# Attention phase: later schedule for the value products, the normalisation of y and the turn of x

A Trainium2 kernel in raw Bass, reviewed for correctness before it was run.

## The reference

~~~python
import numpy as np
import jax
import jax.numpy as jnp
def _softmax(x, axis=-1):
    return jax.nn.softmax(x, axis=axis)
def _gelu(x):
    return jax.nn.gelu(x, approximate=True)
def _silu(x):
    return jax.nn.silu(x)
def _sigmoid(x):
    return jax.nn.sigmoid(x)
def _layernorm(x, axis=-1, eps=1e-05):
    m = jnp.mean(x, axis=axis, keepdims=True)
    v = jnp.var(x, axis=axis, keepdims=True)
    return (x - m) / jnp.sqrt(v + eps)
def _scatter_add(tgt, idx, src, axis=0):
    return tgt.at[idx].add(src)
def _segment_sum(src, seg, n):
    return jax.ops.segment_sum(src, seg, n)
kernel_name = 'mk_macaron_d1_jaxref_r4_7d5bcb'
def setup_inputs(seed: int=0):
    np.random.seed(seed)
    _w = jnp.asarray
    def _L0_attn_setup():
        import jax, jax.numpy as jnp
        import numpy as np
        LOCAL_RADIUS = 127
        TOKENS_PER_BLOCK = 16
        NEG = -1000000000.0
        def _concat_3_blocks(x):
            p = jnp.pad(x, [(0, 0), (1, 1), (0, 0), (0, 0), (0, 0)])
            return jnp.concatenate([p[:, :-2], p[:, 1:-1], p[:, 2:]], axis=2)
        def _softmax_with_extra_logit(x, axis=-1):
            m = jnp.maximum(jax.lax.stop_gradient(x.max(axis, keepdims=True)), 0)
            unnorm = jnp.exp(x - m)
            denom = unnorm.sum(axis, keepdims=True) + jnp.exp(-m)
            return unnorm / denom
        key = jax.random.key(seed)
        ks = jax.random.split(key, 5)
        B, L, D, H, dh = (2, 1024, 256, 16, 64)
        return {'x': jax.random.normal(ks[0], (B, L, D), jnp.float32), 'Wq': jax.random.normal(ks[1], (D, H, dh), jnp.float32) * 0.02, 'Wk': jax.random.normal(ks[2], (D, H, dh), jnp.float32) * 0.02, 'Wv': jax.random.normal(ks[3], (D, H, dh), jnp.float32) * 0.02, 'Wo': jax.random.normal(ks[4], (H, dh, D), jnp.float32) * 0.02}
    _L0_attn_in = _L0_attn_setup()
    def _L0_ffn_setup():
        import jax, jax.numpy as jnp
        import numpy as np
        EPS = 1e-08
        def _ternary_linear(x, w):
            alpha = jnp.mean(jnp.abs(w))
            w_t = jnp.sign(w) * (jnp.abs(w) > 0.5 * alpha).astype(w.dtype)
            w_q = w + jax.lax.stop_gradient(w_t - w)
            d = x.shape[-1]
            rms = jnp.sqrt(jnp.sum(x * x, axis=-1, keepdims=True)) / jnp.sqrt(jnp.asarray(d, x.dtype))
            x_norm = x / (rms + EPS)
            return jnp.einsum('bsd,fd->bsf', x_norm, w_q)
        key = jax.random.key(seed)
        k1, k2, k3 = jax.random.split(key, 3)
        d_model, d_ff = (256, 1024)
        B, S = (4, 1024)
        x = jax.random.normal(k1, (B, S, d_model), dtype=jnp.float32)
        w_up = jax.random.normal(k2, (d_ff, d_model), dtype=jnp.float32) * 0.02
        w_down = jax.random.normal(k3, (d_model, d_ff), dtype=jnp.float32) * 0.02
        return {'x': x, 'w_up': w_up, 'w_down': w_down}
    _L0_ffn_in = _L0_ffn_setup()
    _d = {'L0_attn_x': _L0_attn_in['x'], 'L0_attn_Wq': _L0_attn_in['Wq'], 'L0_attn_Wk': _L0_attn_in['Wk'], 'L0_attn_Wv': _L0_attn_in['Wv'], 'L0_attn_Wo': _L0_attn_in['Wo'], 'L0_ffn_w_up': _L0_ffn_in['w_up'], 'L0_ffn_w_down': _L0_ffn_in['w_down']}
    _x0 = _d['L0_attn_x']
    _d['L0_attn_x'] = jax.random.normal(jax.random.fold_in(jax.random.key(seed), 1), (4, 2048, 256), dtype=_x0.dtype)
    del _x0
    return _d
def reference(L0_attn_x, L0_attn_Wq, L0_attn_Wk, L0_attn_Wv, L0_attn_Wo, L0_ffn_w_up, L0_ffn_w_down):
    def _L0_attn_ref(x, Wq, Wk, Wv, Wo):
        import jax, jax.numpy as jnp
        import numpy as np
        LOCAL_RADIUS = 127
        TOKENS_PER_BLOCK = 16
        NEG = -1000000000.0
        def _concat_3_blocks(x):
            p = jnp.pad(x, [(0, 0), (1, 1), (0, 0), (0, 0), (0, 0)])
            return jnp.concatenate([p[:, :-2], p[:, 1:-1], p[:, 2:]], axis=2)
        def _softmax_with_extra_logit(x, axis=-1):
            m = jnp.maximum(jax.lax.stop_gradient(x.max(axis, keepdims=True)), 0)
            unnorm = jnp.exp(x - m)
            denom = unnorm.sum(axis, keepdims=True) + jnp.exp(-m)
            return unnorm / denom
        B, L, D = x.shape
        H, dh = (Wq.shape[1], Wq.shape[2])
        bl = LOCAL_RADIUS + 1
        nb = L // bl
        G = L // TOKENS_PER_BLOCK
        q = jnp.einsum('bld,dhk->blhk', x, Wq) / jnp.sqrt(jnp.asarray(dh, x.dtype))
        k = jnp.einsum('bld,dhk->blhk', x, Wk)
        v = jnp.einsum('bld,dhk->blhk', x, Wv)
        block_ids = jnp.arange(L) // TOKENS_PER_BLOCK
        one_hot = jax.nn.one_hot(block_ids, G, dtype=x.dtype)
        g = jnp.einsum('bld,lg->bgd', x, one_hot)
        side_k = jnp.einsum('bgd,dhk->bghk', g, Wk)
        side_v = jnp.einsum('bgd,dhk->bghk', g, Wv)
        qb = q.reshape(B, nb, bl, H, dh)
        kb = _concat_3_blocks(k.reshape(B, nb, bl, H, dh))
        vb = _concat_3_blocks(v.reshape(B, nb, bl, H, dh))
        k_cat = jnp.concatenate([kb, jnp.broadcast_to(side_k[:, None], (B, nb, G, H, dh))], axis=2)
        v_cat = jnp.concatenate([vb, jnp.broadcast_to(side_v[:, None], (B, nb, G, H, dh))], axis=2)
        logits = jnp.einsum('bnqhd,bnkhd->bnhqk', qb, k_cat)
        q_idx = jnp.arange(bl)[:, None]
        k_idx = jnp.arange(3 * bl)[None, :]
        rel = k_idx - bl - q_idx
        b_idx = jnp.arange(nb)[:, None, None]
        k_pos = (b_idx - 1) * bl + k_idx
        valid = (jnp.abs(rel) <= LOCAL_RADIUS) & (k_pos >= 0) & (k_pos < L)
        local_bias = jnp.where(valid, 0.0, NEG).astype(logits.dtype)
        side_bias = jnp.zeros((nb, bl, G), logits.dtype)
        bias = jnp.concatenate([local_bias, side_bias], axis=-1)
        logits = logits + bias[None, :, None]
        probs = _softmax_with_extra_logit(logits, axis=-1)
        y = jnp.einsum('bnhqk,bnkhd->bnqhd', probs, v_cat)
        y = y.reshape(B, L, H, dh)
        return jnp.einsum('blhk,hkd->bld', y, Wo)
    def _L0_ffn_ref(x, w_up, w_down):
        import jax, jax.numpy as jnp
        import numpy as np
        EPS = 1e-08
        def _ternary_linear(x, w):
            alpha = jnp.mean(jnp.abs(w))
            w_t = jnp.sign(w) * (jnp.abs(w) > 0.5 * alpha).astype(w.dtype)
            w_q = w + jax.lax.stop_gradient(w_t - w)
            d = x.shape[-1]
            rms = jnp.sqrt(jnp.sum(x * x, axis=-1, keepdims=True)) / jnp.sqrt(jnp.asarray(d, x.dtype))
            x_norm = x / (rms + EPS)
            return jnp.einsum('bsd,fd->bsf', x_norm, w_q)
        h = jax.nn.gelu(_ternary_linear(x, w_up), approximate=False)
        return _ternary_linear(h, w_down)
    x = L0_attn_x
    x = x + 0.5 * _L0_ffn_ref(_layernorm(x, axis=-1), L0_ffn_w_up, L0_ffn_w_down)
    x = x + _L0_attn_ref(_layernorm(x, axis=-1), L0_attn_Wq, L0_attn_Wk, L0_attn_Wv, L0_attn_Wo)
    x = x + 0.5 * _L0_ffn_ref(_layernorm(x, axis=-1), L0_ffn_w_up, L0_ffn_w_down)
    return x
_drawn_inputs = setup_inputs
def setup_inputs(seed=0):
    import zlib
    import numpy as np
    out = dict(_drawn_inputs(seed))
    spreads = {}
    factors = {'L0_attn_Wq': 2.959, 'L0_attn_Wk': 3.139}
    for name, (base, spread) in spreads.items():
        noise = np.random.default_rng([zlib.crc32(name.encode()), seed]).standard_normal(out[name].shape)
        drawn = base * np.exp(spread * noise) if base else spread * noise
        out[name] = jnp.asarray(drawn.astype(out[name].dtype))
    for name, factor in factors.items():
        out[name] = (out[name] * factor).astype(out[name].dtype)
    return out
~~~

## The kernel before

This version passed the check below.

Parts that the change does not touch are left out, as marked.

~~~python
import concourse.bass as bass
import numpy as np
from concourse import mybir
from contextlib import ExitStack
F32 = mybir.dt.float32
F16 = mybir.dt.float16
BF16 = mybir.dt.bfloat16
I32 = mybir.dt.int32
U16 = mybir.dt.uint16
ALU = mybir.AluOpType
ACT = mybir.ActivationFunctionType
AX_X = mybir.AxisListType.X
AX_XY = mybir.AxisListType.XY
P = 128
D = 256
KD = D // P
FF = 1024
NF = FF // P
H, DH = 16, 64
HD = H * DH
NPAIR = H // 2
BATCH, SEQ = 4, 2048
NBLK = BATCH * SEQ // P
BLK_PER_BATCH = SEQ // P
TB = 4
TOK = TB * P
NTILE = NBLK // TB
GROUP = 16
GPB = P // GROUP
LN_EPS = 1e-5
RMS_EPS = 1e-8
NEG = -1.0e30
FRONT, BEHIND = 1, 3
HI, LO = 0, 1
INNER, FIRST, LAST = 0, 1, 2
LEFT, SIDE_TILE, OWN, RIGHT = range(4)
PRELOADED = 2
class Persistent:
    def __init__(self, nc, ctx):
        def sb(name, shape, dt):
            return ctx.enter_context(nc.sbuf_tensor(name, shape, dt))
# ... lines 42 to 60 left out
def ffn_phase(nc, w, x_in=None, out=None):
    first = x_in is not None
    tag = "a" if first else "c"
    LAG, RING_H = 3, 4
    with ExitStack() as ctx:
        def sb(name, shape, dt):
            return ctx.enter_context(nc.sbuf_tensor(f"{name}_{tag}", shape, dt))
        def psum(name, shape, dt=F32):
            return ctx.enter_context(nc.psum_tensor(f"{name}_{tag}", shape, dt))
        def sem(name):
            return ctx.enter_context(nc.semaphore(f"{name}_{tag}"))
# ... lines 72 to 146 left out
        STEPS = range(NBLK + (9 if first else 4))
        CHUNK, CHUNKS, CHUNKS_FROM = 256, KD * HD // 256, 12
# ... lines 149 to 507 left out
                    for j in range(4):
                        m = (4 * n + j) % 16
                        if n < 4:
                            k, f = divmod(m, NF)
                            src = tern_up[:, f, k * P:(k + 1) * P]
                        else:
                            f, k = divmod(m, KD)
                            src = tern_down[:, k, f * P:(f + 1) * P]
                        last = nc.tensor.transpose(weight_bank(n)[:, j * P:(j + 1) * P], src, w.ident16[:])
                    last.then_inc(turn_done, 1)
            def turn_maxima():
                pe.wait_ge(wmax_ready, 9)
                nc.tensor.transpose(g_bank[0:4, 0:P], wmax[:], w.ident32[:]).then_inc(wmax_turned, 1)
            def spread_powers():
                pe.wait_ge(diagonal_ready, 1)
                nc.tensor.matmul(g_bank[:, P:P + 4], ones4[:], diagonal[:], start=True, stop=True).then_inc(pow2_spread, 1)
            if first:
                turn_weights()
            turn(0)
            turn(1)
            for n in STEPS:
                t, i = divmod(n, TB)
                if n < NBLK:
                    up(n)
                if 0 <= n - LAG < NBLK:
                    down(n - LAG)
                if i >= 2 and t + 1 < NTILE:
                    turn(2 * (t + 1) + i - 2)
                if first and n == 8:
                    turn_maxima()
                if first and n == 9:
                    spread_powers()
                if first and i >= 2 and 2 <= t < NTILE + 2:
                    side(2 * (t - 2) + i - 2)
        @block.scalar
        def _(act):
            def x_hi(p):
                act.wait_ge(turned, p + 1)
                if p >= 2:
                    act.wait_ge(up_done, 2 * p - 2)
                nc.scalar.activation(xt[HI][p % 2][:], xT_ps[:], ACT.Copy).then_inc(xhi_ready, 1)
            def second_high(p):
                act.wait_ge(xn2_ready, 2 * p + 2)
                if p >= 2:
                    act.wait_ge(side_done, p - 1)
                nc.scalar.activation(xn2_parts[HI][p % 2], xn2[p % 2], ACT.Copy).then_inc(xn2hi_ready, 1)
            def hidden(n):
                act.wait_ge(up_done, n + 1)
                if n >= 2:
                    act.wait_ge(hlo_ready, n - 1)
                nc.scalar.activation(h[n % 2], h_ps[n % 2][:], ACT.Gelu).then_inc(gelu_done, 1)
                act.wait_ge(gelu_done, n + 1)
                if n >= RING_H:
                    act.wait_ge(h_turned[HI][n % RING_H], 16 * (n // RING_H))
                nc.scalar.activation(h_parts[HI][n % RING_H], h[n % 2], ACT.Copy).then_inc(hhi_ready, 1)
                t, c = divmod(n, TB)
                if n >= 1:
                    act.wait_ge(sq_done, n)
                nc.scalar.activation(squares, h[n % 2], ACT.Square, scale=2.0 * FF ** -0.5,
                                     accum_out=ms[t % 2][:, c:c + 1]).then_inc(sq_done, 1)
            def ternary_weights():
                up = w.w_up[:].rearrange("p k f -> p (k f)")
                down = w.w_down[:].rearrange("p f d -> p (f d)")
                for n in range(8):
                    act.wait_ge(turn_done, n + 1)
                    dst = (up if n < 4 else down)[:, (n % 4) * 512:(n % 4 + 1) * 512]
                    nc.scalar.activation(dst, weight_bank(n), ACT.Copy).then_inc(turn_copied, 1)
            def weight_high(m, c):
                if m == 0 and c == 0:
                    act.wait_ge(inv2_ready, 1)
                nc.scalar.activation(split_weight(m, HI, c), raw[m][:, c * CHUNK:(c + 1) * CHUNK], ACT.Copy,
                                     scale=inv2[:, m:m + 1]).then_inc(high_ready, 1)
            if first:
                ternary_weights()
            x_hi(0)
            x_hi(1)
            for n in STEPS:
                t, i = divmod(n, TB)
                if n < NBLK:
                    hidden(n)
                if i >= 2 and t + 1 < NTILE:
                    x_hi(2 * (t + 1) + i - 2)
                if first and i in (1, 2) and 2 <= t < NTILE + 2:
                    second_high(2 * (t - 2) + i - 1)
                if chunk_of(n):
                    weight_high(*chunk_of(n))
def attention_phase(nc, w):
    V1, Q0, XTR, Q1, YT1, K0, OUTP, K1, YT0, V0 = PLAIN = range(10)
    SK0, SK1, SV0, SV1 = range(10, 14)
    FIRST_ORDER = [SK1, V1, Q0, XTR, Q1, SV1, YT1, K0, OUTP, K1, YT0, V0]
    LAST_ORDER = [V1, Q0, XTR, Q1, YT1, K0, SK0, OUTP, K1, YT0, V0, SV0]
    BANK_OF = {V1: 0, Q0: 1, Q1: 0, K0: 0, OUTP: 1, K1: 0, V0: 1, SK1: 1, SV1: 1, SK0: 0, SV0: 0}
    SIDE_LAST, RIGHT_FIRST, OWN_FIRST = ORDERS = ((LEFT, OWN, RIGHT, SIDE_TILE), (RIGHT, LEFT, OWN, SIDE_TILE),
                                                  (OWN, RIGHT, LEFT, SIDE_TILE))
    MASK_OF = {SIDE_LAST: 0, RIGHT_FIRST: 4, OWN_FIRST: 3}
    PIECES = [[(V1, 0)], [(V1, 1)], [(Q0, 0)], [(Q0, 1)], [(XTR, 0), (Q1, 0)], [(Q1, 1)], [(OUTP, 0)], [(OUTP, 1), (YT1, 0)],
              [(K0, 0)], [(K0, 1)], [(OUTP, 2)], [(OUTP, 3)], [(K1, 0)], [(K1, 1)],
              [(YT0, 0), (V0, 0)], [(V0, 1)]]
    XTR_SLOT = 4
    FIRST_SIDE = {0: SK1, 5: SV1}
    LAST_SIDE = {10: SK0, 15: SV0}
    TURNS = (XTR, YT1, YT0)
    KEYS, QUERIES, VALUES = (K0, K1, SK0, SK1), (Q0, Q1), (V0, V1, SV0, SV1)
    SECOND = (K1, Q1, V1, SK1, SV1, YT1)
    N_PIECES = {k: 1 if k in TURNS else 4 if k == OUTP else 2 for k in range(14)}
    NI = len(PLAIN)
    RING = 4
    SIDE = RING
    U = RING * H
    ROUNDS = BLK_PER_BATCH // RING
    STATS_SLOT, NORM_SLOT = 6, 14
    SCORE_AHEAD, EXP_AHEAD, SPLIT_AHEAD, TURN_AHEAD, PV_LAG = 4, 3, 2, 1, 3
    NBUF = 4
    NPARTS = 6
    CLEARED = 4
    CAST_BY_DVE = 3
    PRE = [(XTR, 0), (Q0, 0), (K0, 0), (XTR, 1), (SK0, 0), (K0, 1), (V0, 0), (V0, 1), (K1, 0), (K1, 1), (Q1, 0),
           (V1, 0), (SV0, 0)]
    FIRST_SCORES = 6
    PRE_ORDER = [kind for kind, _ in PRE]
    PRE_ITEMS = len(PRE)
    with ExitStack() as ctx:
        def sb(name, shape, dt):
            return ctx.enter_context(nc.sbuf_tensor(name, shape, dt))
        def psum(name, shape, dt=F32):
            return ctx.enter_context(nc.psum_tensor(name, shape, dt))
        def sem(name):
            return ctx.enter_context(nc.semaphore(name))
        stats = sb("b_stats", [P, 6], F32)
        mv = sb("b_mean_var", [P, 2], F32)
        var_eps = sb("b_var_eps", [P, 1], F32)
        minus_half = sb("b_minus_half", [P, 1], F32)
        rstd = sb("b_rstd", [P, 1], F32)
        xn = sb("b_x_normed", [P, D], F32)
        xt = [sb(f"b_xT{n}", [P, KD, 2, P], F16) for n in range(2)]
        qs = sb("q_parts", [P, 2, 2, HD], F16)
        kr = sb("k_parts", [P, RING + 1, 2, HD], F16)
        vr = sb("v_parts", [P, RING + 1, 2, HD], F16)
        probs = [sb(f"probs{n}", [P, 4 * P], F32) for n in range(NBUF)]
        parts_of = [sb(f"probs_split{n}", [P, 2, 4 * P], F16) for n in range(NPARTS)]
        pt = [sb(f"probsT{n}", [P, 2 * 4, P], F16) for n in range(NPARTS)]
        bias = sb("minus_max", [P, 2, H], F32)
        sums = sb("prob_sums", [P, 2, H], F32)
        extra = sb("extra_logit", [P, 2, H], F32)
        denom = sb("denominator", [P, H // 2], F32)
        rden = sb("inv_denominator", [P, H // 2], F32)
        y = sb("y", [P, HD // 2], F32)
        yt = sb("yT_parts", [P, 2, NPAIR, P], F16)
        score_ps = [psum(f"score_ps{n}", [P, 4 * P]) for n in range(NBUF)]
        y_ps = [psum(f"y_ps{n}", [P, HD // 2]) for n in range(2)]
        item_ps = [psum(f"item_ps{n}", [P, 4 * P]) for n in range(2)]
        class Events:
            def __init__(self, name, ahead=0):
                self.sem, self.ahead = sem(name), ahead
            def wait(self, eng, n):
                eng.wait_ge(self.sem, n + 1 + self.ahead)
        scores_done = Events("scores_done", 1)
        max_done = Events("max_done")
        exp_done = Events("exp_done")
        phi_done = [sem(f"phi_done{n}") for n in range(4)]
        plo_done = Events("plo_done", NBUF)
        pv_done = Events("pv_done", NPARTS + 1)
        turned = [sem(f"turned_back{n}") for n in range(NPARTS)]
        extra_done = Events("extra_done", 1)
        denom_done = Events("denom_done", 1)
        y_done = Events("y_done", 2)
        item_done = sem("item_done")
        hi_done = sem("hi_done")
        lo_done = sem("lo_done")
        var_done, rstd_done, xn_done = sem("b_var_done"), sem("b_rstd_done"), sem("b_xn_done")
        dve_step, cleared, half_set = sem("b_dve_step"), sem("b_cleared"), sem("half_set")
        y_cleared = sem("y_cleared")
        block = ctx.enter_context(nc.Block())
        class At:
            def __init__(self, b, i):
                self.first, self.last = (isinstance(i, int) and i == 0), (isinstance(i, int) and i == ROUNDS - 1)
                self.round = b * ROUNDS + i
                self.heads = self.round * U
                self.quarters = self.round * (U // 4)
                self.halves = self.round * (2 * RING)
                self.blocks = self.round * RING
                sides = b * 4 + (0 if self.first else 2)
                self.items = self.round * (NI * RING) + (sides + PRE_ITEMS)
                self.his = self.round * ((NI - 1) * RING) + (sides + PRE_ITEMS)
                self.orders = [PLAIN] * RING
                if self.first:
                    self.orders = [FIRST_ORDER] + [PLAIN] * (RING - 1)
                if self.last:
                    self.orders = [PLAIN] * (RING - 1) + [LAST_ORDER]
            def offset(self, j, kind):
                if j < 0:
                    return PLAIN.index(kind) - NI
                return sum(len(o) for o in self.orders[:j]) + self.orders[j].index(kind)
            def item(self, j, kind):
                return self.items + self.offset(j, kind)
            def hi(self, j, kind):
                outputs = j + (kind in self.orders[j][self.orders[j].index(OUTP):]) if j >= 0 else 0
                return self.his + (self.offset(j, kind) - outputs)
            def before(self, j):
                return self.items + sum(len(o) for o in self.orders[:j])
            def place(self, j, kind):
                if kind in TURNS:
                    return y_ps[int(kind != YT0)], None
                prefix = LAST_ORDER if self.first else [*PLAIN]
                order = [*prefix, *(k for o in self.orders for k in o)]
                at = len(prefix) + self.offset(j, kind)
                same = [n for n in range(at) if order[n] not in TURNS and BANK_OF[order[n]] == BANK_OF[kind]]
# ... lines 715 to 721 left out
        def pre_bank(index):
            return y_ps[0] if PRE_ORDER[index] == XTR else \
                item_ps[(sum(k not in TURNS for k in PRE_ORDER[index:]) - 1) % 2]
        def side_item(at, j, h):
# ... lines 726 to 730 left out
        def finished(at, j, h):
            side = side_item(at, j, h)
            return [(j, k) for k, piece in PIECES[h] if piece == N_PIECES[k] - 1] + ([(j, side)] if side else [])
        def due(at, u):
            j, h = divmod(u, H)
# ... lines 736 to 783 left out
        def _(sp):
# ... lines 785 to 788 left out
            def body(at, b):
                for u in range(U):
                    turn_probs(at, u + TURN_AHEAD)
            for v in range(TURN_AHEAD):
                turn_probs(At(0, 0), v)
            batches(sp, body)
            end = End()
            for v in range(TURN_AHEAD - NPARTS, TURN_AHEAD):
                sp.wait_ge(turned[ring(end, v)], turn_count(end, v))
        @block.gpsimd
        def _(pool):
# ... lines 800 to 815 left out
            def body(at, b):
                for u in range(U):
                    j, h = divmod(u, H)
                    split_low(at, u + SPLIT_AHEAD)
                    if h in (6, 14):
                        denominators(at, u + 1)
# ... lines 822 to 832 left out
            denominators(start, -1)
            for v in range(SPLIT_AHEAD):
                split_low(start, v)
            batches(pool, body)
        @block.tensor
        def _(pe):
# ... lines 839 to 881 left out
            def scores(at, v):
# ... lines 883 to 886 left out
                if h == 0 and v:
                    pe.wait_ge(lo_done, at.item(j - 1, SK0 if place == FIRST else K0) + 1)
                if h == H // 2:
                    pe.wait_ge(lo_done, at.item(j, SK1) + 1 if place == FIRST else at.item(j - 1, K1) + 1)
                cols = slice(pair * P, (pair + 1) * P)
                todo, started = tiles_of(at, v), False
# ... lines 893 to 899 left out
                        even = nc.tensor.matmul(score_ps[v % NBUF][:, t * P:(t + n) * P],
                                                qs[0:DH, j % 2, q_part, cols], kr[0:DH, slot:slot + n, k_part, cols],
                                                start=not started, stop=ends, skip_group_check=True)
                        odd = nc.tensor.matmul(score_ps[v % NBUF + 1][:, t * P:(t + n) * P],
                                               qs[DH:P, j % 2, q_part, cols], kr[DH:P, slot:slot + n, k_part, cols],
                                               start=not started, stop=ends, skip_group_check=True)
                        started = True
                even.then_inc(scores_done.sem, 1)
                odd.then_inc(scores_done.sem, 1)
            def values(at, v):
                j, h = divmod(v, H)
                if h == 0:
                    pe.wait_ge(lo_done, at.before(j))
                if h == H // 2:
                    pe.wait_ge(lo_done, at.item(j, YT1) + 1)
                if not started(at, v):
                    pe.sem_inc(pv_done.sem, 1)
                    return
                pe.wait_ge(turned[ring(at, v)], turn_count(at, v))
                out = y_ps[half(v)][:, (h % 8) * DH:(h % 8 + 1) * DH]
                low = 4 if place_of(at, v) == INNER else 3
                passes = [(t, slot, a, b) for t, slot in tiles_of(at, v) for a, b in ((HI, HI), (HI, LO), (LO, HI))]
                for n, (t, slot, a, b) in enumerate(passes):
                    last = nc.tensor.matmul(out, pt[ring(at, v)][:, low * a + t, :],
                                            vr[:, slot, b, h * DH:(h + 1) * DH],
                                            start=(n == 0), stop=(n == len(passes) - 1))
                last.then_inc(pv_done.sem, 1)
            def side_source(b):
                return lambda k, s: w.g[:, k, s, bass.ts(b, P)]
            def block_item(at, b, j, kind, pieces):
                index = at.item(j, kind)
                bank, gap = at.place(j, kind)
                if kind == XTR:
                    y_done.wait(pe, at.halves + 2 * j - 1)
                    turn_x(bank, at.blocks + j + 2)
                    return
                if kind == YT0:
                    turn_y(0, at.halves + 2 * j)
                    return
                if kind == YT1:
                    pe.wait_ge(lo_done, at.item(j, XTR) + 1)
                    turn_y(1, at.halves + 2 * j - 1)
                    return
                if 0 in pieces:
                    bank_free(index, gap)
                if kind == OUTP:
                    project_out(bank, at.item(j, YT1), pieces)
                elif kind in (SK0, SV0):
                    project(kind, bank, side_source(b + 1), pieces)
                elif kind in (SK1, SV1):
                    project(kind, bank, side_source(b), pieces)
                else:
                    if kind == K0 and 0 in pieces:
                        pe.wait_ge(lo_done, at.item(j, XTR) + 1)
                    project(kind, bank, block_source(j if kind in (K0, K1, V0) else j + 1), pieces)
            pe.sem_inc(pv_done.sem, NPARTS + 1 - PV_LAG)
            pe.sem_inc(scores_done.sem, 1)
            for index, (kind, n) in enumerate(PRE):
                if index == FIRST_SCORES:
                    pe.wait_ge(lo_done, FIRST_SCORES)
                    for v in range(0, SCORE_AHEAD, 2):
                        scores(At(0, 0), v)
                if kind == XTR:
                    turn_x(y_ps[0], n)
                    continue
                earlier = [m for m in range(index) if PRE_ORDER[m] not in TURNS]
                if len(earlier) > 1:
                    bank_free(index, index - earlier[-2])
                pe.wait_ge(lo_done, PRE.index((XTR, n)) + 1)
                project(kind, pre_bank(index), side_source(0) if kind in (SK0, SV0) else block_source(n))
            def body(at, b):
                for u in range(U):
                    j, h = divmod(u, H)
                    if u % NBUF == 0:
                        for pair in range(0, NBUF, 2):
                            scores(at, u + SCORE_AHEAD + pair)
                    side = side_item(at, j, h)
                    if side == SK1:
                        block_item(at, b, j, side, (0, 1))
                    for kind, piece in PIECES[h]:
                        if kind not in TURNS:
                            block_item(at, b, j, kind, (piece,))
                    if h == XTR_SLOT:
                        block_item(at, b, j, XTR, (0,))
                    if side in (SK0, SV0, SV1):
                        block_item(at, b, j, side, (0, 1))
                    values(at, u - PV_LAG)
                    for kind, piece in PIECES[h]:
                        if kind in (YT0, YT1):
                            block_item(at, b, j, kind, (piece,))
            pe.wait_ge(cleared, CLEARED)
            pe.wait_ge(y_cleared, 1)
            pe.wait_ge(lo_done, PRE_ITEMS)
            batches(pe, body)
            end = End()
            values(end, -3)
            values(end, -2)
            values(end, -1)
            turn_y(1, end.halves - 1)
            pe.wait_ge(lo_done, end.items)
            project_out(item_ps[0], end.items)
        def destination(kind, part, xt_parity, slot):
            c = int(kind in SECOND)
            if kind == XTR:
                return xt[xt_parity][:, :, part, :]
            if kind in KEYS:
                return kr[:, slot, part, 512 * c:512 * c + 512]
            if kind in QUERIES:
                return qs[:, slot, part, 512 * c:512 * c + 512]
            if kind in VALUES:
                return vr[:, slot, part, 512 * c:512 * c + 512]
            return yt[:, part, 4 * c:4 * c + 4, :]
        def result(kind, bank):
            if kind == XTR:
                return bank[:, 0:KD * P].rearrange("p (k n) -> p k n", k=KD)
            return bank[:].rearrange("p (c n) -> p c n", c=4) if kind in (YT0, YT1) else bank[:]
        def ring_slot(j, kind):
            if kind in QUERIES:
                return (j + 1) % 2
            return SIDE if kind in (SK0, SK1, SV0, SV1) else (j + (1 if kind == V1 else 2)) % RING
        @block.scalar
        def _(act):
            def high(kind, index, bank, xt_parity, slot, waits=()):
                act.wait_ge(item_done, index + 1)
                for s, n in waits:
                    act.wait_ge(s, n)
                dst, src = destination(kind, HI, xt_parity, slot), result(kind, bank)
                nc.scalar.activation(dst, src, ACT.Copy).then_inc(hi_done, 1)
            def item(at, j, kind):
                if kind == OUTP:
                    return
                waits = []
                if kind in (Q0, Q1, K0, K1, SK1):
                    waits = [(scores_done.sem, at.heads + H * j + scores_done.ahead)]
                if kind == SK0:
                    waits = [(scores_done.sem, at.heads + H * j + H // 2 + scores_done.ahead)]
                if kind == V0:
                    waits = [(pv_done.sem, at.heads + H * j + pv_done.ahead)]
                if kind == SV0:
                    waits = [(pv_done.sem, at.heads + (H * j + H // 2) + pv_done.ahead)]
                if kind == SV1:
                    waits = [(pv_done.sem, at.heads + pv_done.ahead)]
                high(kind, at.item(j, kind), at.place(j, kind)[0], j % 2, ring_slot(j, kind), waits)
            def exponentials(at, v):
                j, h = divmod(v, H)
                max_done.wait(act, at.heads + v)
                cols = columns(place_of(at, v))
                nc.scalar.activation(probs[v % NBUF][:, cols], probs[v % NBUF][:, cols], ACT.Exp, bias=bias[:, j % 2, h:h + 1],
                                     scale=-1.0, accum_out=sums[:, j % 2, h:h + 1]).then_inc(exp_done.sem, 1)
                if h % 8 == 7:
                    eight = slice(h - 7, h + 1)
                    nc.scalar.activation(extra[:, j % 2, eight], bias[:, j % 2, eight],
                                         ACT.Exp).then_inc(extra_done.sem, 1)
            def split_high(at, v):
                if v % 4 == CAST_BY_DVE:
                    return
                cols = columns(place_of(at, v))
                exp_done.wait(act, at.heads + v)
                if started(at, v - NPARTS):
                    act.wait_ge(turned[ring(at, v)], turn_count(at, v - NPARTS))
                nc.scalar.activation(parts_of[ring(at, v)][:, HI, cols], probs[v % NBUF][:, cols],
                                     ACT.Copy).then_inc(phi_done[v % 4], 1)
            def body(at, b):
                for u in range(U):
                    for n, kind in due(at, u):
                        item(at, n, kind)
                    split_high(at, u + SPLIT_AHEAD)
                    exponentials(at, u + EXP_AHEAD)
                    for n, kind in due_late(at, u):
                        item(at, n, kind)
            act.sem_inc(extra_done.sem, 1)
            for index, (kind, n) in enumerate(PRE):
                high(kind, index, pre_bank(index), n % 2, SIDE if kind in (SV0, SK0) else n)
                if index == FIRST_SCORES:
                    act.wait_ge(cleared, CLEARED)
                if FIRST_SCORES <= index < FIRST_SCORES + EXP_AHEAD:
                    v = index - FIRST_SCORES
                    exponentials(At(0, 0), v)
                    if v < SPLIT_AHEAD:
                        split_high(At(0, 0), v)
            batches(act, body)
            end = End()
            high(YT1, end.items, y_ps[1], 0, 0)
        @block.vector
        def _(dve):
            count = {"base": 0, "n": 0}
            def mark(ins):
                count["n"] += 1
                ins.then_inc(dve_step, 1)
            def step_done():
                dve.wait_ge(dve_step, count["base"] + count["n"])
            def low(kind, hi_index, bank, xt_parity, slot):
                dve.wait_ge(hi_done, hi_index + 1)
                dst, hi = (destination(kind, part, xt_parity, slot) for part in (LO, HI))
                src = result(kind, bank)
                nc.vector.tensor_tensor(dst, src, hi, ALU.subtract).then_inc(lo_done, 1)
            def largest(at, v):
                j, h = divmod(v, H)
                cols = columns(place_of(at, v))
                scores_done.wait(dve, at.heads + v)
                plo_done.wait(dve, at.heads + v - NBUF)
                nc.vector.tensor_tensor_reduce(out=probs[v % NBUF][:, cols], in0=score_ps[v % NBUF][:, cols],
                                               in1=mask_of(at, v), scale=w.neg_qk_scale[:], scalar=0.0, op0=ALU.add,
                                               op1=ALU.min, accum_out=bias[:, j % 2, h:h + 1]).then_inc(max_done.sem, 1)
            def split_high(at, v):
                if v % 4 != CAST_BY_DVE:
                    return
                cols = columns(place_of(at, v))
                exp_done.wait(dve, at.heads + v)
                if started(at, v - NPARTS):
                    dve.wait_ge(turned[ring(at, v)], turn_count(at, v - NPARTS))
                nc.vector.tensor_copy(parts_of[ring(at, v)][:, HI, cols], probs[v % NBUF][:, cols]
                                      ).then_inc(phi_done[v % 4], 1)
            def add_out(index, n, bank):
                dve.wait_ge(item_done, index + 1)
                nc.vector.scalar_tensor_tensor(out=w.block(n), in0=bank[:, 0:D], scalar=w.vo_scale[:],
                                               in1=w.block(n), op0=ALU.mult, op1=ALU.add).then_inc(lo_done, 1)
            def moments(n):
                mark(nc.vector.bn_stats(stats[:], w.block(n)))
            def mean_variance():
                step_done()
                mark(nc.vector.bn_aggr(mv[:], stats[:]))
            def add_eps():
                step_done()
                nc.vector.tensor_scalar(var_eps[:], mv[:, 1:2], LN_EPS, None, ALU.add).then_inc(var_done, 1)
            def statistics(n):
                moments(n)
                mean_variance()
                add_eps()
            def normalise_x(n, items_before):
                dve.wait_ge(rstd_done, n + 1)
                if items_before is not None:
                    dve.wait_ge(item_done, items_before)
                nc.vector.tensor_scalar(xn[:], w.block(n), mv[:, 0:1], rstd[:], ALU.subtract,
                                        ALU.mult).then_inc(xn_done, 1)
            def invert_denominators(at, v):
                denom_done.wait(dve, at.halves + 2 * (v // H) + half(v))
                mark(nc.vector.reciprocal(rden[:], denom[:]))
            def normalise_y(at, v, items_before):
                step_done()
                pv_done.wait(dve, at.heads + v)
                dve.wait_ge(item_done, items_before)
                nc.vector.tensor_tensor(y[:].rearrange("p (h e) -> p h e", h=8),
                                        y_ps[half(v)][:].rearrange("p (h e) -> p h e", h=8),
                                        rden[:].unsqueeze(2).broadcast_to([P, 8, DH]),
                                        ALU.mult).then_inc(y_done.sem, 1)
            nc.vector.memset(y_ps[1][:], 0.0).then_inc(y_cleared, 1)
            nc.vector.memset(yt[:, :, 0:NPAIR // 2], 0.0).then_inc(cleared, 1)
            statistics(0)
            normalise_x(0, None)
            dve.sem_inc(y_done.sem, 1)
            for index, (kind, n) in enumerate(PRE):
                if index == FIRST_SCORES:
                    dve.wait_ge(cleared, CLEARED)
                if FIRST_SCORES <= index < FIRST_SCORES + SCORE_AHEAD:
                    largest(At(0, 0), index - FIRST_SCORES)
                low(kind, index, pre_bank(index), n % 2, SIDE if kind in (SV0, SK0) else n)
                if kind == XTR:
                    statistics(n + 1)
                    normalise_x(n + 1, index + 1)
            def item(at, j, kind):
                if kind == OUTP:
                    add_out(at.item(j, kind), at.blocks + j - 1, at.place(j, kind)[0])
                else:
                    low(kind, at.hi(j, kind), at.place(j, kind)[0], j % 2, ring_slot(j, kind))
            before = count["n"]
            PER_ROUND = RING * (2 + 2)
            def body(at, b):
                count["base"], count["n"] = at.round * PER_ROUND + before, 0
                for u in range(U):
                    j, h = divmod(u, H)
                    if u % NBUF:
                        split_high(at, u + SPLIT_AHEAD)
                        largest(at, u + SCORE_AHEAD)
                    for n, kind in due(at, u):
                        item(at, n, kind)
                    if u % NBUF == 0:
                        split_high(at, u + SPLIT_AHEAD)
                        largest(at, u + SCORE_AHEAD)
                    if h == STATS_SLOT:
                        moments(at.blocks + j + 3)
                    if h == STATS_SLOT + 1:
                        mean_variance()
                        add_eps()
                    if h == NORM_SLOT:
                        normalise_x(at.blocks + j + 3, at.item(j, XTR) + 1)
                    if h in (2, 10):
                        invert_denominators(at, u - 3)
                    if h in (3, 11):
                        normalise_y(at, u - 4, at.before(j) if h == 3 else at.item(j, YT1) + 1)
                    for n, kind in due_late(at, u):
                        item(at, n, kind)
                assert count["n"] == PER_ROUND
            batches(dve, body)
            end = End()
            count["base"], count["n"] = before + PER_ROUND * BATCH * ROUNDS, 0
            invert_denominators(end, -1)
            normalise_y(end, -1, end.items)
            low(YT1, end.his, y_ps[1], 0, 0)
            add_out(end.items + 1, NBLK - 1, item_ps[0])
_INS = ["L0_attn_x", "L0_attn_Wq", "L0_attn_Wk", "L0_attn_Wv", "L0_attn_Wo", "L0_ffn_w_up", "L0_ffn_w_down"]
def build(nc, x, wq, wk, wv, wo, w_up, w_down, out):
    with ExitStack() as ctx:
        w = Persistent(nc, ctx)
        prepare(nc, w, x, wq, wk, wv, wo, w_up, w_down)
        ffn_phase(nc, w, x_in=x)
        attention_phase(nc, w)
        ffn_phase(nc, w, out=out)
def kernel(**inputs):
    import concourse.bacc as _bacc
    from concourse.bass_utils import run_bass_kernel_spmd as _run
    nc = _bacc.Bacc("TRN2", target_bir_lowering=False, num_devices=1)
    arrays, args = {}, []
    for name in _INS:
        a = np.ascontiguousarray(inputs[name])
        arrays[f"in_{name}"] = a
        args.append(nc.dram_tensor(f"in_{name}", a.shape, mybir.dt.from_np(a.dtype), kind="ExternalInput").ap())
    args.append(nc.dram_tensor("out_x", (BATCH, SEQ, D), F32, kind="ExternalOutput").ap())
    build(nc, *args)
    r = _run(nc, [arrays], core_ids=[0])
    return r.results[0]["out_x"]
~~~

## The change

The probs-times-values matmuls run one head later behind the scores (`PV_LAG` 4 instead of 3), which gives the DMA transposes of the probabilities one more slot before the tensor engine needs them. The reciprocal of the denominators, the normalisation of y, and the turn of the next x block, which shares `y_ps[1]`, move with it. The epilogue gains one more `values` call to drain the longer lag.

~~~diff
--- before.py
+++ after.py
@@ -599,12 +599,12 @@
     BANK_OF = {V1: 0, Q0: 1, Q1: 0, K0: 0, OUTP: 1, K1: 0, V0: 1, SK1: 1, SV1: 1, SK0: 0, SV0: 0}
     SIDE_LAST, RIGHT_FIRST, OWN_FIRST = ORDERS = ((LEFT, OWN, RIGHT, SIDE_TILE), (RIGHT, LEFT, OWN, SIDE_TILE),
                                                   (OWN, RIGHT, LEFT, SIDE_TILE))
     MASK_OF = {SIDE_LAST: 0, RIGHT_FIRST: 4, OWN_FIRST: 3}
-    PIECES = [[(V1, 0)], [(V1, 1)], [(Q0, 0)], [(Q0, 1)], [(XTR, 0), (Q1, 0)], [(Q1, 1)], [(OUTP, 0)], [(OUTP, 1), (YT1, 0)],
+    PIECES = [[(V1, 0)], [(V1, 1)], [(Q0, 0)], [(Q0, 1)], [(Q1, 0)], [(XTR, 0), (Q1, 1)], [(OUTP, 0)], [(OUTP, 1), (YT1, 0)],
               [(K0, 0)], [(K0, 1)], [(OUTP, 2)], [(OUTP, 3)], [(K1, 0)], [(K1, 1)],
               [(YT0, 0), (V0, 0)], [(V0, 1)]]
-    XTR_SLOT = 4
+    XTR_SLOT = 5
     FIRST_SIDE = {0: SK1, 5: SV1}
     LAST_SIDE = {10: SK0, 15: SV0}
     TURNS = (XTR, YT1, YT0)
     KEYS, QUERIES, VALUES = (K0, K1, SK0, SK1), (Q0, Q1), (V0, V1, SV0, SV1)
@@ -615,9 +615,9 @@
     SIDE = RING
     U = RING * H
     ROUNDS = BLK_PER_BATCH // RING
     STATS_SLOT, NORM_SLOT = 6, 14
-    SCORE_AHEAD, EXP_AHEAD, SPLIT_AHEAD, TURN_AHEAD, PV_LAG = 4, 3, 2, 1, 3
+    SCORE_AHEAD, EXP_AHEAD, SPLIT_AHEAD, TURN_AHEAD, PV_LAG = 4, 3, 2, 1, 4
     NBUF = 4
     NPARTS = 6
     CLEARED = 4
     CAST_BY_DVE = 3
@@ -991,8 +991,9 @@
             pe.wait_ge(y_cleared, 1)
             pe.wait_ge(lo_done, PRE_ITEMS)
             batches(pe, body)
             end = End()
+            values(end, -4)
             values(end, -3)
             values(end, -2)
             values(end, -1)
             turn_y(1, end.halves - 1)
@@ -1182,12 +1183,12 @@
                         mean_variance()
                         add_eps()
                     if h == NORM_SLOT:
                         normalise_x(at.blocks + j + 3, at.item(j, XTR) + 1)
-                    if h in (2, 10):
-                        invert_denominators(at, u - 3)
                     if h in (3, 11):
-                        normalise_y(at, u - 4, at.before(j) if h == 3 else at.item(j, YT1) + 1)
+                        invert_denominators(at, u - 4)
+                    if h in (4, 12):
+                        normalise_y(at, u - 5, at.before(j) if h == 4 else at.item(j, YT1) + 1)
                     for n, kind in due_late(at, u):
                         item(at, n, kind)
                 assert count["n"] == PER_ROUND
             batches(dve, body)
~~~

## The check

The check is the build for the chip, then a run in the instruction-level simulator with its race detector on. The run must end, and the outputs must be finite and agree with the reference within bounds. The ways it can end:

A. it passes
B. a data race: two accesses to the same memory (SBUF, PSUM or DRAM) that nothing orders, a PSUM bank conflict among them
C. a semaphore race: a wait that different increments can meet, or an increment or clear that is not ordered with a wait and can change what the wait sees
D. deadlock or hang: instructions wait on each other for ever, whether the build finds the cycle, the simulator stops, or the run times out
E. NaN or inf turns up in an output or on the way
F. wrong values: finite, but they differ from the reference by more than the check allows
G. a read of memory that was never written or still holds another tile's data, or an access out of bounds
H. the build refuses the kernel: no space, an operand or instruction that the hardware rules do not allow, or a check of the builder such as low-precision accumulation
I. the chip stops the program with an error

## The review, before the run

**`pv_done` counts.** The preamble adds `NPARTS + 1 - PV_LAG` = 3. The four unstarted calls `values(at, -4..-1)` add 4. The total is 7, which equals `ahead`, so `pv_done.wait(n)` still means that head n is finished. The epilogue drains -4 to -1, all in block -1 with h = 12..15. Safe.

**`y_ps` and `y`.** Head 15 of the previous block is now issued in slot 3. The DVE inverts in slot 3 (`u - 4` = -1) and normalises in slot 4 (`u - 5` = -1). XTR follows in slot 5 behind `y_done.wait(pe, at.halves + 2 * j - 1)`.

For the other half, head 7 is in slot 11, the inversion in 11 and the normalisation in 12, with YT0 in 14. Head 8 enters `y_ps[1]` in slot 12 behind `lo_done >= at.item(j, YT1) + 1`. Head 0 enters `y_ps[0]` in slot 4 behind `at.before(j)`. The shift is consistent, and `dve_step` still gets 4 marks per block.

**Rings.** `turn_probs` runs at u + 1. If it reuses a `pt` buffer after head u - 5, that head is issued in PE slot u - 1, so there is no cycle. V0, SV0 and SV1 wait for heads that PE issues in slots no later than their own. No operand shape changes.

**`item_done`, the place that deserves the least trust.** This is one counter, and each consumer waits for its item's position in `orders`. `PLAIN` and `FIRST_ORDER` still put XTR before Q1. `finished` also yields XTR before Q1 from the new `[(XTR, 0), (Q1, 1)]`.

The PE body does not follow the list order. It first issues every piece with `if kind not in TURNS`, and only then runs `if h == XTR_SLOT: block_item(at, b, j, XTR, (0,))`. In the old version slot 4 held Q1 piece 0, which completes nothing, so XTR incremented first and Q1 finished in slot 5. Now slot 5 issues Q1 piece 1, the completing one, before XTR.

Numbers for round 0, block 0: `at.items` = 13, and `FIRST_ORDER` gives XTR index 16 and Q1 index 17. PE raises `item_done` to 14 (SK1), 15 (V1), 16 (Q0), 17 (Q1) and 18 (XTR). ACT's `high(XTR)` executes `act.wait_ge(item_done, index + 1)`, that is 17, and Q1 satisfies it. ACT then copies `y_ps[1][:, 0:256]` into `xt` while PE still has the two XTR transposes into that bank to do. `item` adds no other wait for XTR.

**Could another chain order them?** ACT's exponentials know only about scores through head 8, issued in slot 4 with heads 9 to 11. The next scores come in slot 8, behind YT1 in slot 7, and YT1 itself waits for `lo_done` of XTR. So nothing PE issues after YT1 can precede this ACT read. ACT's explicit `pv_done` waits, for V0, SV0 and SV1, do not cover it either. The `turned` chain reaches head 1 (slot 5) only around head 13 of the splits, which is far too late.

The DVE's `low(XTR)` waits only on `hi_done`, so it inherits the same hole. `normalise_x` uses the same count to protect `xn`.

The result is an unordered PE write against an ACT read, and then a DVE read, of one PSUM bank. The Trainium skill, "PSUM — Partial Sum Buffer", says that two engines on the same bank and quadrant at once is a collision. The bank holds zeros from the `y_cleared` memset or older finite data, so NaN or an unwritten read is not expected first. If nothing flagged the race, `xt` could hold stale y values and the outputs would be wrong.

**Deadlock.** Q1's `high` waits for both increments, and XTR depends on nothing that follows it. No cycle was found.

Chances: A 4%, B 86%, C 2%, D 3%, E 0.5%, F 3%, G 0.5%, H 0.5%, I 0.5%.

Forecast: B

## The result

The version failed with a data race.

~~~text
PsumBankConflict: PSUM bank conflict (core 0): Activation READ(y_ps1) and the earlier DVE READ(y_ps1) both use PSUM bank 5, partitions 0-31, and nothing orders them: the earlier instruction is DVE instruction #770 and engine Activation is only synchronized with DVE instructions through #769. Two engines may not access one 2048-byte PSUM bank within the same 32-partition quadrant at the same time, reads included and whether or not their bytes overlap (here partitions 0-127 on DVE and 0-127 on Activation): the bank is one single-ported RAM per partition and the hardware does not arbitrate. On trn2 the NEFF runs to completion and NRT reports TRAINIUM_NC_ERROR_TYPE_PSUM_COLLISION (NRT_EXEC_COMPLETED_WITH_ERR, code 1004), a colliding read can return corrupted data and a colliding Activation or DVE write is mostly dropped; measured for every pairing of a PE write, an Activation read or write and a DVE read or write in one block, clean across quadrants and across banks. Order the two with a semaphore wait, or put them on different banks. (neuron-cc's scheduler fences such pairs, in a pass concourse does not run; Tile serializes the accesses to each PSUM bank.)
Prior Instruction I-46327 : DVE TensorTensor wait:S[item_done]>=13 out=[dt.float32@y_set:[[512, 128], [1, 512]]] in=[dt.float32@y_ps1_set:[[512, 128], [1, 512]], dt.float32@inv_denominator_set:[[8, 128], [1, 8], [0, 64]]] op=AluOpType.mult  update:S[y_done]++1
Current Instruction I-40264 : ACT Activation wait:S[item_done]>=17 out=[dt.float16@b_xT0_set:[[512, 128], [256, 2], [1, 128]]] in=[dt.float32@y_ps1_set:[[512, 128], [1, 256]], 0, 1, 0] func=ActivationFunctionType.Copy  update:S[hi_done]++1
~~~

## The repair

A later version passed the same check. Against the failing version:

~~~diff
--- before.py
+++ after.py
@@ -970,23 +970,23 @@
             def body(at, b):
                 for u in range(U):
                     j, h = divmod(u, H)
                     if u % NBUF == 0:
                         for pair in range(0, NBUF, 2):
                             scores(at, u + SCORE_AHEAD + pair)
                     side = side_item(at, j, h)
                     if side == SK1:
                         block_item(at, b, j, side, (0, 1))
+                    if h == XTR_SLOT:
+                        block_item(at, b, j, XTR, (0,))
                     for kind, piece in PIECES[h]:
                         if kind not in TURNS:
                             block_item(at, b, j, kind, (piece,))
-                    if h == XTR_SLOT:
-                        block_item(at, b, j, XTR, (0,))
                     if side in (SK0, SV0, SV1):
                         block_item(at, b, j, side, (0, 1))
                     values(at, u - PV_LAG)
                     for kind, piece in PIECES[h]:
                         if kind in (YT0, YT1):
                             block_item(at, b, j, kind, (piece,))
             pe.wait_ge(cleared, CLEARED)
             pe.wait_ge(y_cleared, 1)
             pe.wait_ge(lo_done, PRE_ITEMS)
~~~

## Which parts matter

Each of these was run through the same check:

- only the part of the repair at lines 979 to 979 (from `for kind, piece in PIECES[h]:`) of the failing version: failed with a data race ("PsumBankConflict: PSUM bank conflict (core 0): Activation READ(y_ps1) and the earlier PE WRITE(y_ps1) both use PSUM bank 5, partitions 0-31, and nothing orders them: the earlier instruction is PE instruction #2315 and engine Activation is only synchronized with PE instructions through #2301. Two engines may not access one 2048-byte PSUM bank within the same 32-partition quadrant at the same time, reads included and whether or not their bytes overlap (here partitions 0-127 on PE and 0-127 on Activation): the bank is one single-ported RAM per partition and")
- only the part of the repair at lines 982 to 983 (from `if h == XTR_SLOT:`) of the failing version: failed with a data race, as before

## Why

The fault is a disagreement between two orders: the order in which PE increments `item_done`, and the order in which its consumers count it.

`high` waits with `act.wait_ge(item_done, index + 1)`. The index follows the item's position in `PLAIN`, `FIRST_ORDER` or `LAST_ORDER`, and all three put XTR just before Q1. The counter does not say which item raised it.

PE does not issue in list order. Its body first runs all pieces under `if kind not in TURNS:` and only afterwards `if h == XTR_SLOT:`. Before the change slot 4 held XTR and the first piece of Q1, and Q1 finished in slot 5, so XTR counted first. The change put XTR beside Q1's last piece: `[(XTR, 0), (Q1, 1)]` with `XTR_SLOT = 5`. Now Q1 finishes first and takes XTR's count. The body of `project` is left out above; that it increments on the last piece is inferred from `finished` and from the results.

The printed waits fit the first round, first block. There `at.items` is 13 and `FIRST_ORDER` gives SK1 13, V1 14, Q0 15, XTR 16, Q1 17. The ACT copy into `b_xT0` with `S[item_done]>=17` is XTR's high part. The DVE multiply with `S[item_done]>=13` is `normalise_y` in slot 4, whose bound is `at.before(j)` = 13. It reads `y_ps[1]`, since `u - 5` is -1 there, the second half of the previous block.

The link between those two runs through PE. XTR's `y_done.wait(pe, at.halves + 2 * j - 1)` holds it behind that multiply, so XTR's own increment would tell ACT that the DVE read is over. Q1's increment comes earlier in PE's stream, before that wait. ACT starts on it without learning about the multiply. Two reads of bank 5 by different engines are then unordered, which is the message. The same early start leaves XTR's PE write unordered with ACT's read; the tool stopped at the other pair.

The repair moves the XTR call ahead of the loop over pieces. In slot 5 XTR then increments before Q1, and before SV1 where there is one, as in the lists. The count 17 again means that XTR is finished, and PE's wait on `y_done` lies before it. This restores the ordering; it does not merely quiet the checker.

Both parts of the move are needed:

- With only the insertion at 979, XTR is issued twice a block, once more than the lists provide for. It failed with an ACT read against a PE write of `y_ps1`. Which turn or block was involved is not shown.
- With only 982 to 983 removed, body issues no XTR and Q1 still takes its count. It failed with a data race as before.

`PV_LAG` 4, the extra `values(end, -4)` and the shifted DVE slots stay unchanged in the passing version, so they are not the fault. Whether keeping XTR in slot 4 with `PV_LAG` 4 would also pass was not run.

## On a chip

It would be a real hazard on a chip. The Trainium skill, "PSUM — Partial Sum Buffer", says that two engines on one bank and quadrant at once raise a collision error, reads against reads included, and that colliding reads mostly return wrong data; by the code, ACT could also copy `y_ps[1]` into `xt` before the transposes wrote it. Whether the accesses really overlap depends on timing, and no chip run is shown.

## The review in hindsight

The review was right. The deciding step was to set PE's issue order in slot 5 against the positions in `FIRST_ORDER` and count: "16 (Q0), 17 (Q1) and 18 (XTR)", against ACT's wait of 17. It then looked for another chain that might order ACT and found none.

One flaw is real. It named the pair as PE's write against ACT's read, with the later DVE read in `low`. The tool stopped at ACT's read against the DVE read in `normalise_y`. That pair follows from the same count: Q1's increment precedes PE's wait on `y_done`, so at that copy ACT also lacks the link to the multiply that XTR's increment would have given. The review quoted that wait when it checked `y_ps` and judged "The shift is consistent", but did not carry it into the list of what ACT had lost.

## What to carry to other kernels

When one counter serves several kinds of work and consumers wait for a position in a list, check after every move in the schedule that the producer increments in that list's order, within a slot as well as between slots. An increment taken by the wrong item can also lose the waits that stood in front of the right one, so look for every access that was ordered only through it. In PSUM that includes reads of one bank and quadrant by two engines, which the skill page counts as collisions when they happen at once.
